# A change to a kernel

A Trainium2 kernel in raw Bass. Each change is traced through the code before it is run; then its result is given, and at the end why.

## The inputs

From the reference program:

~~~python
kernel_name = 'mk_conv_attn_hybrid_d4_conv_nchw128_0f295e'
~~~

The reference program's inputs, by name, type and shape:

~~~text
x: float32 [16, 128, 28, 28]
L0_conv_W: float32 [128, 128, 3, 3]
L1_conv_w1: float32 [128, 128, 3, 3]
L1_conv_w2: float32 [128, 128, 3, 3]
L1_conv_gamma1: float32 [128]
L1_conv_beta1: float32 [128]
L1_conv_mean1: float32 [128]
L1_conv_var1: float32 [128]
L1_conv_gamma2: float32 [128]
L1_conv_beta2: float32 [128]
L1_conv_mean2: float32 [128]
L1_conv_var2: float32 [128]
L2_attn_W: float32 [128, 128]
L2_attn_v: float32 [128]
L2_ffn_router_w: float32 [128, 8]
L2_ffn_router_b: float32 [8]
L2_ffn_expert_w: float32 [8, 128, 128]
L2_ffn_expert_b: float32 [8, 128]
L3_attn_W: float32 [384, 128]
L3_attn_b: float32 [384]
L3_ffn_sigma: float32 [16]
L3_ffn_phi: float32 [4096, 16]
L3_ffn_M_u: float32 [4, 3, 128, 128]
L3_ffn_M_phi_plus: float32 [4, 16, 128, 128]
L3_ffn_M_phi_minus: float32 [4, 16, 128, 128]
L3_ffn_log_weights: float32 [4]
L3_ffn_gumbel: float32 [4]
~~~

## The kernel

This version passes the check below. Parts that the changes do not touch are left out, as marked.

~~~python
from contextlib import ExitStack
import numpy as np
import concourse.bass as bass
from concourse import mybir
F32 = mybir.dt.float32
BF16 = mybir.dt.bfloat16
ALU = mybir.AluOpType
ACT = mybir.ActivationFunctionType
AX = mybir.AxisListType
RMAX = bass.bass_isa.ReduceOp.max
C = 128; HW = 28; T = HW * HW; PW = HW + 2; HALF = T // 2; ROWS = HW // 2
TAPS = 9; RING = 4; ROUND = 1.5 * 2.0 ** 23; LEVELS = 15.0
# ... lines 13 to 17 left out
BLOCKED = T // 128 * 128
natural = lambda a: a.rearrange("p (q r) -> p r q", q=4)
natural3 = lambda a: a.rearrange("p (t q r) -> p t r q", q=4, r=32)
# ... lines 21 to 25 left out
        at = {FIRST_MERGED + int((k + g / 4) * (steps - FIRST_MERGED - 6) / MERGED): r for k, r in enumerate(sorted(rows))}
# ... lines 27 to 60 left out
def conv_layers(nc, ai, x1, NP):
    with ExitStack() as ctx:
        sb = lambda n, s, d=F32: ctx.enter_context(nc.sbuf_tensor("c_" + n, s, d))
        pb = lambda n, s, d=F32: ctx.enter_context(nc.psum_tensor("c_" + n, s, d))
# ... lines 65 to 75 left out
        ring = sb("ring", [128, RING, 4, 2 * T])
        stats = sb("stats", [128, 2, 2, 6]); mv = sb("mv", [128, 2, 2]); gmv = sb("gmv", [128, 2, 2]); pad = sb("pad", [128, 2])
# ... lines 78 to 111 left out
        def _(sp):
# ... lines 113 to 122 left out
            def one_pair(p, buf, first, last, pp=None):
                if not last:
                    wait(sp, s_x1, 4 * p)
                    wait(sp, s_x, 16 * p + 16)
                    sp.dma_start(xin2[:, 1 - buf], ai["x"][bass.ds(p + 1, 1)].rearrange("a i c t -> c (a i) t")).then_inc(s_x, 16)
# ... lines 128 to 132 left out
        def _(pool):
# ... lines 134 to 141 left out
            pool.affine_select(out=onehot[:, :], in_=onehot[:, :], compare_op=ALU.not_equal, fill=1.0, base=-31, pattern=[[1, 63]], channel_multiplier=0).then_inc(s_pool, 1)
            g3 = group_avg[:, :].rearrange("p (g k) -> p g k", k=4)
            pool.affine_select(out=g3, in_=g3, compare_op=ALU.is_ge, fill=0.0, base=0, pattern=[[-4, 32], [0, 4]], channel_multiplier=1).then_inc(s_pool, 1)
            pool.wait_ge(s_pool, 9)
            pool.affine_select(out=g3, in_=g3, compare_op=ALU.is_ge, fill=0.0, base=3, pattern=[[4, 32], [0, 4]], channel_multiplier=-1).then_inc(s_pool, 1)
# ... lines 147 to 150 left out
        def _(pe):
# ... lines 152 to 159 left out
            def conv(out, w, src, im, h, done):
# ... lines 161 to 205 left out
        def _(act):
# ... lines 207 to 209 left out
            act.activation(w0_neg[:, :, :], w0[:, :, :], ACT.Copy, scale=-1.0).then_inc(s_wact, 1)
# ... lines 211 to 217 left out
            def tail(d):
                for c in range(4):
                    yield AT_A1[c]
                    wait(act, s_c1, 4 * d + c + 1)
                    act.activation(act1[:, c, :], pst[:, c % 3, 0:HALF], ACT.Relu, scale=bn_q[:, 0:1], bias=bn_shift[:, 0:1]).then_inc(s_a1, 1)
# ... lines 223 to 243 left out
        def _(dve):
            class Chain:
                n = 0; turn = None
                def do(self, ins): self.n += 1; ins.then_inc(s_v, 1)
                def sync(self): dve.wait_ge(s_v, self.n if self.turn is None else conv_layers.K * self.turn + self.n)
# ... lines 249 to 261 left out
            k.link(dve.tensor_scalar(wmax_all[:, :], wmax_all[:, :], 2.0, None, ALU.mult))
            k.link(dve.reciprocal(wscale[:, :], wmax_all[:, :]))
            for q, wq in enumerate((wq1, wq2)):
                k.link(dve.tensor_scalar(wq[:, :, :], wq[:, :, :], wscale[:, q:q + 1], 0.5, ALU.mult, ALU.add))
                k.link(dve.tensor_scalar(wq[:, :, :], wq[:, :, :], LEVELS, ROUND, ALU.mult, ALU.add))
                k.link(dve.tensor_scalar(wq[:, :, :], wq[:, :, :], ROUND, 2.0, ALU.subtract, ALU.mult))
# ... lines 268 to 270 left out
            k.link(dve.tensor_tensor(bn_scale[:, :], bn[:, 0:2], bn_std[:, :], ALU.mult))
            k.link(dve.tensor_tensor(bn_shift[:, :], bn[:, 4:6], bn_scale[:, :], ALU.mult))
            k.link(dve.tensor_tensor(bn_shift[:, :], bn[:, 2:4], bn_shift[:, :], ALU.subtract))
            k.link(dve.tensor_scalar(bn_q[:, 0:1], bn_scale[:, 0:1], 1.0 / LEVELS, None, ALU.mult))
            k.link(dve.tensor_scalar(bn_q[:, 1:2], bn_scale[:, 1:2], 1.0 / LEVELS ** 2, None, ALU.mult))
            dve.wait_ge(s_pool, 10)
            def normalize(q, buf):
                xin, xn = xin2[:, buf], xn2[:, buf]
                for im in range(2):
                    for h in range(2):
                        yield AT_GN["stats"] + 2 * im + h
                        if im == 0 and h == 0: wait(dve, s_x, 16 * q + 16)
                        k.do(dve.bn_stats(stats[:, im, h, :], xin[:, im, h * HALF:(h + 1) * HALF]))
                yield AT_GN["aggr"]
                k.sync()
                k.do(dve.memset(pad[:, 0:1], 0.0))
                for im in range(2):
                    dve.bn_aggr(mv[:, im, :], stats[:, im, :, :]).then_inc(s_stat, 1)
# ... lines 289 to 293 left out
                dve.tensor_tensor(dev2[:, :], dev[:, :], dev[:, :], ALU.mult).then_inc(s_dev, 1)
# ... lines 295 to 301 left out
                for im in range(2):
                    yield AT_GN["xn"] + 2 * im
                    dve.tensor_scalar(xn[:, im, 1:1 + HW, 1:1 + HW], plane(xin[:, im, :]), gmv[:, im, 0:1], grstd[:, im:im + 1], ALU.subtract, ALU.mult).then_inc(s_xn, 1)
# ... lines 305 to 308 left out
            def box_sums(p, buf):
                xn = xn2[:, buf]
# ... lines 311 to 321 left out
            def distance_read(d, buf):
                yield AT_X1
                for c in range(4):
# ... lines 325 to 328 left out
                    dve.scalar_tensor_tensor(out=rows(x1p, im, h), in0=plane(acc[:, c, 0:HALF]), scalar=-2.0, in1=plane(xin2[:, buf, im, h * HALF:(h + 1) * HALF]), op0=ALU.mult, op1=ALU.add).then_inc(s_x1, 1)
            def quant(d, c):
# ... lines 331 to 333 left out
                k.do(dve.tensor_scalar(act1[:, c, :], act1[:, c, :], 1.0, LEVELS, ALU.min, ALU.mult))
# ... lines 335 to 339 left out
            def result(d, c):
# ... lines 341 to 343 left out
                dve.scalar_tensor_tensor(out=plane(tmp[:, c, :]), in0=plane(pst[:, (c + 1) % 3, 0:HALF]), scalar=bn_q[:, 1:2], in1=rows(x1p, im, h), op0=ALU.mult, op1=ALU.add).then_inc(s_accr, 1)
# ... lines 345 to 349 left out
                k.do(dve.tensor_scalar(tmp[:, c, :], tmp[:, c, :], 1.0, LEVELS, ALU.min, ALU.mult))
# ... lines 351 to 353 left out
                if h == 1:
# ... lines 355 to 358 left out
                    dve.tensor_scalar(natural3(x1o[:, im, 0:BLOCKED]), both[:, 0:BLOCKED].rearrange("p (t r q) -> p t r q", r=32, q=4), 1.0 / LEVELS, None, ALU.mult).then_inc(s_o, 1)
                    dve.tensor_scalar(x1o[:, im, BLOCKED:T], both[:, BLOCKED:T], 1.0 / LEVELS, None, ALU.mult).then_inc(s_o, 1)
            def tail(d): return [quant(d, c) for c in range(4)] + [result(d, c) for c in range(4)]
            seen = {}
            def one_pair(p, buf, first, last, pp=None):
                if pp is not None and k.turn is None: k.turn = pp; seen["at"] = k.n
                if pp is None and k.turn is not None:
                    K = k.n - seen["at"]
                    assert K == conv_layers.K, K
                    k.turn = None; k.n = seen["at"] + K * ((NP - 2) // 2)
                tracks = [box_sums(p, buf)]
                if not first: tracks = [distance_read(p - 1, 1 - buf)] + tracks + tail(p - 1)
                if not last: tracks.append(normalize(p + 1, 1 - buf))
                xn = xn2[:, buf]
                def body(done):
                    wait(dve, s_xn, 2 * p + 2)
                    for s, step in enumerate(DISTANCE):
                        wait(dve, s_free, NSTEP * p + s + 1 - RING)
                        for g in range(4):
                            kind, tap, r, e = step[g]
                            if e == "vec":
                                dve.tensor_scalar(tile4(ring[:, s % RING, g, :]), window(xn, tap), w0[:, tap, 4 * r + g:4 * r + g + 1], 0.0, ALU.subtract, ALU.max).then_inc(s_tv, 1)
                        for g in range(4):
                            kind, tap, r, e = step[g]
                            if kind == "merged":
                                wait(dve, s_ta, ACT_UP[-1] * p + ACT_UP[s])
                                for im in range(2):
                                    half = plane(ring[:, s % RING, g, T * im:T * (im + 1)])
                                    dve.scalar_tensor_tensor(out=half, in0=xn[:, im, TAP_B // 3:TAP_B // 3 + HW, TAP_B % 3:TAP_B % 3 + HW], scalar=w0[:, TAP_B, 4 * r + g:4 * r + g + 1], in1=half, op0=ALU.max, op1=ALU.add).then_inc(s_tv, 1)
# ... lines 388 to 392 left out
            if k.turn is not None: raise AssertionError
conv_layers.K = 56
NT = 7
TOK_ROWS = [128] * 6 + [16]
TAIL = TOK_ROWS[-1]
TP = 128 * NT
RINGS = 5
EXPERTS = 8
NK = 16
SEG = [(196, 392), (98, 196), (49, 98), (0, 49)]
HALVES = [((196, 392), [0]), ((0, 196), [1, 2, 3])]
QUART = HALF // 2
WIDE = [(0, 384), (384, T)]
ORDER = [0, 4, 1, 3, 2, 5, 6]
POS = {blk: pos for pos, blk in enumerate(ORDER)}
STEPS = {0: 32, 4: 16, 1: 32, 3: 16, 2: 32, 5: 7}
# ... lines 409 to 415 stand in the diff
LN_EPS = 1e-5
# ... lines 417 to 428 stand in the diff
    for r in step_rows(blk, k):
        first = 4 * r if blk < 5 else 4 * PER_STEP[blk] * k
        out.append((r, first, wd - first, o)); o += 4 * (wd - first)
    return out
def filled_at(blk, k):
    r, first, w, o = pieces(blk, k)[-1]
    return o + 4 * w
def step_rows(blk, k):
# ... lines 437 to 439 left out
assert len(SLOTS) == NS and NS % RINGS == 0
SLOT = max(filled_at(*slot) for slot in SLOTS)
# ... lines 442 to 444 left out
LEAD_DVE = RINGS - 1
LEAD_ACT = 3
USES = ["m2", "out2", "m3", "out3", "m4", "out4", "m5", "out5", "m6", "out6",
        "fill0a", "fill0b", "m0", "out0", "fill1a", "fill1b", "m1", "out1",
        "x0", "x1", "t0", "t1", "w0", "w1"]
USE = {name: j + 1 for j, name in enumerate(USES)}
OLD_USES = USE["out6"]; NEXT_USES = 6
GROUP = 4
BATCHES = {min(GROUP * B + GROUP - 1, NS - 1) for B in range((NS + GROUP - 1) // GROUP)}
# ... lines 454 to 475 stand in the diff
AT_MIX = [2, 34, 66, 98]
def token_layers(nc, ai, x1, out_dram, NI):
    mixd = nc.dram_tensor("mix_scratch", (2 * NK, 128, 4, 128), F32, kind="Internal").ap()
    with ExitStack() as ctx:
        sb = lambda n, s, d=F32: ctx.enter_context(nc.sbuf_tensor("t_" + n, s, d))
        pb = lambda n, s, d=F32: ctx.enter_context(nc.psum_tensor("t_" + n, s, d))
        sem = lambda n: ctx.enter_context(nc.semaphore("t_" + n))
        TW = HALF + 1
        WORK = FILTS * 2 * TW + MIXES * 512 + 2048 + UTS * HALF + T
        work = sb("filter_work", [128, WORK])
        mixu = sb("mixu", [128, 4, 3, 128])
        ident = sb("ident", [128, 128]); causal = sb("causal", [128, 128]); causal6 = sb("causal6", [128, TAIL]); half = sb("half", [128, 128]); same = sb("same", [128, 32]); vhot = sb("vhot", [128, 63]); vcol = sb("vcol", [128, 1])
# ... lines 488 to 493 left out
        stats = sb("stats", [128, NT, 6]); mv = sb("mv", [128, NT, 2]); var = sb("var", [128, NT]); rstd = sb("rstd", [128, NT])
        small = sb("small", [128, 64]); pad = sb("pad", [128, 8]); corner = sb("corner", [128, TAIL * TAIL])
        S = sb("S", [128, NT, TP]); ring = sb("ring", [128, RINGS, SLOT]); ET = sb("ET", [128, NT, 128]); ones = sb("ones", [128, 128]); diag = sb("diag", [128, 128])
        ATw = sum(T - 128 * i for i in range(NT)); ATp = ATw + TP - T
        DW = T + TP + NT * 129 + ATp
# ... lines 499 to 509 left out
        toep = carve([FILTS, 2, TW]); mixr = carve([MIXES, 4, 128]); U2 = carve([2, 2, 4, 128]); UT = carve([UTS, HALF]); res = carve([T])
        carve = carver(work, WORK)
        mp = carve([NK, 128]); mrun = carve([NK, 2, 128])
        msum = mp
        carve = carver(side, DW)
        mm_ = carve([NK, 128]); mdif = carve([NK, 128]); mu = carve([3, 128])
        carve = carver(side, DW)
        logit = carve([NT, 8]); prob = carve([NT, 8]); gt = carve([NT, 8, 8]); eq = carve([NT, 8, 8]); gateT = carve([TP], 8)
        carve = carver(side, DW)
        qT = carve([T]); kT = carve([TP]); vaug = carve([NT, 129]); AT = carve([ATp])
        assert NT * 144 + TP <= 2 * T + NT * 129 + TP - T
# ... lines 521 to 529 stand in the diff
        s_credit = sem("scored"); s_mrun = sem("mix_summed")
        s_fmade = sem("soft_bank_written"); s_fread = sem("soft_bank_read")
        dch = sem("vec_chain")
        x_in = Ev("x_in", 16)
        lnv = Ev("ln_var", 3); lns = Ev("ln_rstd", 3); lnB = Ev("ln_out", 3); pBT = Ev("ln_turned", 3); eBT = Ev("ln_channels", 4)
        lnv0 = Ev("ln0_var", 1); lns0 = Ev("ln0_rstd", 1); lnB0 = Ev("ln0_out", 1); tok_in = Ev("tokens_ready", 2)
        sums = Ev("sums", SUMS[-1]); th = Ev("tanhs", NS); csum = Ev("corner_sum", 1); cth = Ev("corner_tanh", 1); pK = Ev("corner_scored", 1)
        Sev = Ev("scores_out", 18); mx = Ev("row_max", 7); ex = Ev("exps", 7)
        pL = Ev("logits", 1); sub8 = Ev("logits_less_max", 1); exp8 = Ev("logits_exp", 1); gate = Ev("gates", 1); pGT = Ev("gates_turned", 1); eGT = Ev("gates_turned_out", 1)
# ... lines 539 to 541 left out
        pU = Ev("times_turned", 2); eU = Ev("times", 1); pR = Ev("rest_turned", 1); eR = Ev("rest", 2); pF = Ev("old_turned", 4); eF = Ev("old_filled", 4); pC = Ev("filtered", 64); eC = Ev("filtered_out", 64); pZ = Ev("mixed", 64)
# ... lines 543 to 546 left out
        def W(e, ev, k, b):
            v = ev.k * b + k
            if not isinstance(v, int) or v > 0:
                e.wait_ge(ev.s, v)
# ... lines 551 to 555 left out
        def scored(pos):
            return sum(3 if blk < 5 else 2 if blk == 5 else 1 for blk in ORDER[:pos + 1])
        assert scored(6) == Sev.k
# ... lines 559 to 582 left out
        def _(sp):
# ... lines 584 to 589 left out
            def load_x(b, p):
                W(sp, sums, 1, b - 1)
                sp.dma_start(proj2[:, p, 0:T], x1[bass.ds(b, 1)].rearrange("a c t -> c (a t)")).then_inc(x_in.s, 16)
# ... lines 593 to 602 left out
            def store(d):
                W(sp, out_ready, 2, d)
                sp.dma_start(out_dram[bass.ds(d, 1)].rearrange("a c t -> c (a t)"), res).then_inc(stored.s, 16)
            def load_mix(d):
                def filters(j):
                    half, n = divmod(2 * j, 2 * NK)
                    cols = HALVES[half][0][1] + 1
# ... lines 610 to 612 left out
                for m in range(4 * NK):
                    half, n = divmod(m, 2 * NK)
                    m0, m1 = HALVES[half][1][0], HALVES[half][1][-1] + 1
# ... lines 616 to 633 left out
        def _(pool):
            pool.memset(ident[:, :], 0.0).then_inc(s_pc, 1)
            pool.memset(vhot[:, :], 0.0).then_inc(s_pc, 1)
# ... lines 637 to 639 left out
            pool.memset(proj2[:, :, T:TP], 0.0).then_inc(s_pc, 1)
            pool.memset(side[:, :], 0.0).then_inc(s_pc, 1)
            pool.memset(S[:, :, T:TP], 0.0).then_inc(s_pc, 1)
            pool.memset(S[:, 6, 768:T], 0.0).then_inc(s_pc, 1)
# ... lines 644 to 647 left out
            pool.affine_select(out=ident[:, :], in_=ident[:, :], compare_op=ALU.not_equal, fill=1.0, base=0, pattern=[[-1, 128]], channel_multiplier=1).then_inc(s_pc, 1)
            pool.affine_select(out=vhot[:, :], in_=vhot[:, :], compare_op=ALU.not_equal, fill=1.0, base=-31, pattern=[[1, 63]], channel_multiplier=0).then_inc(s_pc, 1)
            pool.affine_select(out=causal6[:, :], in_=causal6[:, :], compare_op=ALU.is_ge, fill=0.0, base=0, pattern=[[1, TAIL]], channel_multiplier=-1).then_inc(s_pc, 1)
            pool.affine_select(out=lower[:, :, :], in_=lower[:, :, :], compare_op=ALU.is_gt, fill=0.0, base=0, pattern=[[1, 8], [-1, 8]], channel_multiplier=0).then_inc(s_pc, 1)
# ... lines 652 to 655 left out
            for q in range(4):
                pool.memset(S[:, q, 0:128], 1.0).then_inc(s_pc, 1)
            pool.wait_ge(s_pc, 20)
            for q in range(4):
                pool.affine_select(out=S[:, q, 0:128].rearrange("p (q r) -> p q r", q=4), in_=S[:, q, 0:128].rearrange("p (q r) -> p q r", q=4), compare_op=ALU.is_ge, fill=0.0, base=127 * q, pattern=[[1, 4], [4, 32]], channel_multiplier=-4).then_inc(s_pc, 1)
# ... lines 661 to 669 left out
        def _(pe):
# ... lines 671 to 679 left out
            def next_image(b, p, i):
                tok, nrm, proj = tok2[:, p], nrm2[:, p], proj2[:, p]
                parts = (range(0, 4), range(4, 7))
                for h in range(2):
# ... lines 684 to 686 left out
                    transposes(lambda t: proj[:, 128 * t:128 * t + 128], lambda t: psF[:, 128 * (t - 4 * h):128 * (t - 4 * h) + 128], s_fmade, parts[h])
                for h in range(2):
# ... lines 689 to 691 left out
                    transposes(lambda t: nrm[:, t, 0:128], lambda t: psF[:, 128 * (t - 4 * h):128 * (t - 4 * h) + 128], s_fmade, parts[h])
                for h, (lo, hi) in enumerate(WIDE):
                    yield AT_NEXT["w"][h]
                    bank(f"w{h}", b)
                    pe.matmul(psF[:, 0:hi - lo], wa[:, :], proj[:, lo:hi], start=True, stop=True).then_inc(s_fmade, 1)
            def fill(name, blk, b, ts):
                bank(name, b)
                transposes(lambda t: S[:, blk, 128 * t:128 * t + 128], lambda t: psF[:, 128 * (t - ts[0]):128 * (t - ts[0]) + 128], s_fmade, ts)
            def spread_max(name, blk, b, d):
                R = TOK_ROWS[blk]
                W(pe, mx, blk + 1, d)
                bank(name, b)
                pe.matmul(psF[:, 0:R], ones[0:R, :], diag[0:R, 0:R], start=True, stop=True).then_inc(s_fmade, 1)
            def attend(name, blk, b, d, nrm):
                R = TOK_ROWS[blk]
                W(pe, ex, blk + 1, d)
                bank(name, b)
                for t in tiles:
                    ins = pe.matmul(psF[0:R, 0:129], ET[0:TOK_ROWS[t], t, 0:R], nrm[0:TOK_ROWS[t], t, :], start=(t == 0), stop=(t == 6))
                ins.then_inc(s_fmade, 1)
            def soft_old(blk, b, d, nrm):
                at = AT_OLD[blk]
                if blk < 6:
                    yield at["fill"]
                    W(pe, Sev, scored(POS[blk]), d)
                    if blk == 2: W(pe, eU, 0, d)
                    W(pe, eF, blk - 2, d)
                    transposes(lambda t: S[:, blk, 128 * t:128 * t + 128], lambda t: psB[:, 128 * (t - blk):128 * (t - blk) + 128], pF.s, range(blk, NT))
# ... lines 720 to 723 left out
            def soft_new(blk, b, nrm):
                at = AT_NEW[blk]
                yield at["fill"][0]
                W(pe, Sev, scored(POS[blk]), b)
                fill(f"fill{blk}a", blk, b, range(blk, blk + 4))
                yield at["fill"][1]
                fill(f"fill{blk}b", blk, b, range(blk + 4, NT))
# ... lines 731 to 734 left out
            def after(d):
                def ln(L):
                    W(pe, lnB, L + 1, d)
                    transposes(lambda t: nrmA[:, t, :], lambda t: psB[:, 128 * t:128 * t + 128], pBT.s)
                yield AT_LN[0]["turn"]
# ... lines 740 to 744 left out
                for t in tiles:
                    ins = pe.matmul(psB[:, 8 * t:8 + 8 * t], nrmT[:, 128 * t:128 * t + 128], rw[:, :], start=True, stop=True)
                ins.then_inc(pL.s, 1)
                yield AT_MOE["turn"]
                W(pe, gate, 1, d)
                transposes(lambda t: prob[:, t, :], lambda t: psB[0:8, 128 * t:128 * t + 128], pGT.s)
                yield AT_MOE["bias"]
                W(pe, eGT, 1, d)
                for t in tiles:
                    ins = pe.matmul(psB[:, 128 * t:128 * t + 128], gateT[:, 128 * t:128 * t + 128], eb[:, :], start=True, stop=True)
                ins.then_inc(pEB.s, 1)
                for i in range(14):
# ... lines 757 to 760 left out
                    pe.matmul(psB[:, 512 * h:512 * h + 512], nrmT[:, 128 * t:128 * t + 128], ew[:, 512 * h:512 * h + 512], start=True, stop=True).then_inc(pY.s, 1)
                yield AT_LN[1]["turn"]
                ln(1)
                for a, at in ((0, AT_LIN["q"]), (1, AT_LIN["k"])):
# ... lines 765 to 767 left out
                    for h in range(2):
                        ins = pe.matmul(psB[:, 512 * h:512 * h + HALF], wqkv[:, 128 * a:128 * a + 128], nrmT[:, HALF * h:HALF * (h + 1)], start=True, stop=True)
                    ins.then_inc(pQ.s, 1)
                yield AT_LIN["v"]
                W(pe, zm, 2, d)
                for t in tiles:
                    ins = pe.matmul(psB[:, 128 * t:128 * t + 128], nrmT[:, 128 * t:128 * t + 128], wqkv[:, 256:384], start=True, stop=True)
                ins.then_inc(pV.s, 1)
                for i in tiles:
                    yield AT_LIN["a"][i]
                    wd = T - 128 * i
# ... lines 779 to 781 left out
                    o = 0 if wd > 512 else 512 * (i % 2)
                    for c0 in range(0, wd, 512):
                        c1 = min(wd, c0 + 512)
                        ins = pe.matmul(psB[:, o + c0:o + c1], kT[:, 128 * i:128 * i + 128], qT[:, 128 * i + c0:128 * i + c1], start=True, stop=True)
                    ins.then_inc(pAT.s, 1)
                for t in tiles:
                    yield AT_LIN["n"][t]
                    if t == 0: W(pe, eAT, 7, d)
                    if t >= 2: W(pe, eN, t - 1, d)
                    for i in range(t + 1):
                        ins = pe.matmul(psB[:, 512 * (t % 2):512 * (t % 2) + 129], AT[:, ATo[i] + 128 * (t - i):ATo[i] + 128 * (t - i) + 128], vaug[:, i, :], start=(i == 0), stop=(i == t))
                    ins.then_inc(pN.s, 1)
                yield AT_LN[2]["turn"]
                ln(2)
            last_old = lambda d: NI - 1 if isinstance(d, int) and d == NI - 1 else d + 1
            def turn_u(d):
                yield AT_STU["u"]
                W(pe, eBT, 4, d)
                for par in range(2):
                    for i in range(4):
                        c0 = 2 + par + 256 * i
                        ins = pe.transpose(psB[:, 512 * par + 128 * i:512 * par + 128 * i + 128], nrmU[:, c0:c0 + 255:2], ident[:, :])
                    ins.then_inc(pU.s, 1)
            def spectral(d, p):
                U = U2[:, p]
                sums2 = lambda lo, hi, t0: psZ[:, :, lo - t0:hi - t0]
                def turn_res():
                    W(pe, eU, 1, d)
                    W(pe, eF, 4, last_old(d))
                    transposes(lambda t: tokA[:, t, :], lambda t: psB[:, 128 * t:128 * t + 128], pR.s)
                def autoregressive(half):
                    (t0, t1), branches = HALVES[half]
                    W(pe, out_ready, half, d)
                    for j in range(3):
                        for s in branches:
                            lo, hi = SEG[s]
                            c0 = 2 - j + 2 * lo
                            pe.matmul(sums2(lo, hi, t0), mixu[:, s, j, :], nrmU[:, c0:c0 + 2 * (hi - lo)].rearrange("p (t a) -> p a t", a=2), start=(j == 0 and s == branches[0]), stop=False, skip_group_check=True)
                def conv(u):
                    j, par = divmod(u, 2)
# ... lines 822 to 829 stand in the diff
                    for i in tiles_in:
                        c0 = max(t0, 128 * i)
                        ins = pe.matmul(out[:, :, c0 - t0:t1 - t0], U[:, src, i, :], toep[:, j % FILTS, :, 1 - shift + c0 - 128 * i:1 - shift + t1 - 128 * i],
                                        start=(i == 0), stop=(i == tiles_in[-1]), skip_group_check=True)
                    ins.then_inc(pC.s, 1)
                def mixin(m):
                    j, f = divmod(m, 2)
                    half, n = divmod(m, 2 * NK)
                    (t0, t1), branches = HALVES[half]
                    W(pe, mix_in[m % MIXES], 16 * (m // MIXES + 1), d)
                    W(pe, eC, 2 * j + 2, d)
                    for s in branches:
                        lo, hi = SEG[s]
                        ins = pe.matmul(sums2(lo, hi, t0), mixr[:, m % MIXES, s, :], UT[:, 2 * j % UTS:2 * j % UTS + 2, QUART * f + lo - t0:QUART * f + hi - t0],
                                        start=False, stop=(n == 2 * NK - 1), skip_group_check=True)
                    ins.then_inc(pZ.s, 1)
                todo = [(AT_STU["res"], 0, turn_res, ())]
                todo += [(AT_STU["ar"][half], 1, autoregressive, (half,)) for half in range(2)]
                for u in range(4 * NK):
                    todo += [(AT_STU["conv"][u], 3, conv, (u,)), (AT_STU["mix"][u], 2, mixin, (u,))]
                for at, _, part, args in sorted(todo, key=lambda x: x[:2]):
                    yield at
                    if part is conv and args == (0,): W(pe, eU, 1, d)
                    part(*args)
            def one_pass(b, p, bb=None):
                tracks = []
                if not no(b, 0):
                    tracks += [soft_old(blk, b, b - 1, nrm2[:, 1 - p]) for blk in range(2, 7)]
                tracks += [soft_new(blk, b, nrm2[:, p]) for blk in range(2)]
                if not no(b, NI - 1): tracks.append(next_image(b, 1 - p, b + 1))
                if not no(b, 0): tracks += [after(b - 1), turn_u(b - 1)]
# ... lines 861 to 882 stand in the diff
                run([soft_old(blk, NI, NI - 1, nrm2[:, 1]) for blk in range(2, 7)] + [after(NI - 1), turn_u(NI - 1), spectral(NI - 2, 0)], alone)
                run([spectral(NI - 1, 1)], alone)
            passes(pe, lambda: run([next_image(-1, 0, 0)], alone), one_pass, last)
        @block.scalar
        def _(act):
            act.wait_ge(s_set, 2)
            act.activation(sm8[:, 4:8], sm8[:, 0:4], ACT.Exp).then_inc(s_setp, 1)
            act.activation(sg[:, :], sg[:, :], ACT.Sqrt).then_inc(s_setp, 1)
            act.wait_ge(s_setp, 2)
            act.activation(sg[:, :], sg[:, :], ACT.Sqrt).then_inc(s_setp, 1)
            def next_image(b, p):
                proj = proj2[:, p]
                for h, (lo, hi) in enumerate(((0, 512), (512, T))):
                    yield AT_NEXT["tev"][h]
                    act.wait_ge(s_fmade, use(f"t{h}", b))
                    act.activation(proj[:, lo:hi], psF[:, 0:hi - lo], ACT.Copy).then_inc(s_fread, 1)
                for h, (lo, hi) in enumerate(WIDE):
                    yield AT_NEXT["wev"][h]
                    act.wait_ge(s_fmade, use(f"w{h}", b))
                    if h: act.activation(proj[:, BLOCKED:T], psF[:, 384:hi - lo], ACT.Copy)
                    act.activation(proj[:, lo:lo + 384].rearrange("p (t r q) -> p t r q", r=32, q=4), natural3(psF[:, 0:384]), ACT.Copy).then_inc(s_fread, 1)
            def in_order(dst, done):
                act.activation(dst[:, 0:BLOCKED].rearrange("p (t r q) -> p t r q", r=32, q=4), natural3(psB[:, 0:BLOCKED]), ACT.Copy).then_inc(done.s, 1)
                act.activation(dst[:, BLOCKED:T], psB[:, BLOCKED:T], ACT.Copy).then_inc(done.s, 1)
            def soft(blk, b, at):
                yield at["exp"]
                R = TOK_ROWS[blk]
                act.wait_ge(s_fread, use(f"m{blk}", b))
                act.activation(ET[:, :, 0:R], ET[:, :, 0:R], ACT.Exp).then_inc(ex.s, 1)
            def after(d):
                def ln(L):
                    W(act, pBT, L + 1, d)
                    if L < 2: act.activation(nrmT[:, :], psB[:, 0:TP], ACT.Copy).then_inc(eBT.s, 1)
                    else: in_order(nrmU[:, 2:2 + T], eBT)
                yield AT_LN[0]["evac"]
                ln(0)
                yield AT_MOE["exp"]
                W(act, sub8, 1, d)
                act.activation(prob[:, :, :], logit[:, :, :], ACT.Exp).then_inc(exp8.s, 1)
                yield AT_MOE["evac"]
                W(act, pGT, 1, d)
                act.activation(gateT[:, :], psB[0:8, 0:TP], ACT.Copy).then_inc(eGT.s, 1)
                yield AT_LN[1]["evac"]
                ln(1)
                for a, at in ((0, AT_LIN["eq"]), (1, AT_LIN["ek"])):
# ... lines 928 to 930 left out
                yield AT_LN[2]["evac"]
                ln(2)
            def turn_u(d, p):
                yield AT_STU["uev"]
                W(act, pU, 2, d)
                act.activation(U2[:, p], psB[:, :].rearrange("p (a b c) -> p a b c", a=2, b=4), ACT.Copy).then_inc(eU.s, 1)
            def spectral(d):
                def residual():
                    W(act, pR, 1, d)
                    W(act, stored, 0, d)
                    in_order(res, eR)
                for u in range(4 * NK):
                    at = AT_STU["conved"][u]
                    if u and AT_STU["conved"][u - 1] < AT_STU["resev"] <= at:
                        yield AT_STU["resev"]
                        residual()
# ... lines 947 to 953 stand in the diff
                tracks += [soft(blk, b, AT_NEW[blk]) for blk in range(2)]
                if not no(b, NI - 1): tracks.append(next_image(b, 1 - p))
                if not no(b, 0): tracks += [after(b - 1), turn_u(b - 1, 1 - p)]
                if not no(b, 0) and not no(b, 1): tracks.append(spectral(b - 2))
                def body(step):
                    for st, (blk, k) in enumerate(SLOTS):
                        n = filled_at(blk, k)
                        W(act, sums, SUMS[st], b)
                        act.activation(ring[:, st % RINGS, 0:n], ring[:, st % RINGS, 0:n], ACT.Tanh).then_inc(th.s, 1)
                        step(st - LEAD_ACT)
                    W(act, csum, 1, b)
                    act.activation(corner[:, :], corner[:, :], ACT.Tanh).then_inc(cth.s, 1)
# ... lines 966 to 971 left out
        def _(dve):
            class Chain:
                n = 0; turn = None
                def do(self, ins): self.n += 1; ins.then_inc(dch, 1)
                def sync(self): dve.wait_ge(dch, self.n if self.turn is None else token_layers.K * self.turn + self.n)
# ... lines 977 to 980 left out
            dve.tensor_scalar(vhot[:, :], vhot[:, :], vcol[:, 0:1], None, ALU.mult).then_inc(s_set, 1)
            for q in range(4):
                c.do(dve.tensor_copy(causal[32 * q:32 * q + 32, :], S[32 * q:32 * q + 32, q, 0:128]))
            c.link(dve.tensor_reduce(same[:, :], ident[:, :].rearrange("p (q r) -> p r q", q=4), AX.X, ALU.add))
            c.link(dve.tensor_scalar(half[:, :].rearrange("p (r q) -> p r q", q=4), same[:, :].unsqueeze(2).to_broadcast([128, 32, 4]), -0.5, 1.0, ALU.mult, ALU.add))
# ... lines 986 to 992 left out
            c.link(dve.tensor_scalar(soft_w, soft_w, sm8[:, 10:11], None, ALU.mult))
# ... lines 994 to 996 left out
            for i in range(4):
                c.link(dve.tensor_tensor(hard[:, i:i + 1], hard[:, i:i + 1], rem, ALU.mult))
# ... lines 999 to 1001 left out
            for i in range(4):
                c.do(dve.tensor_scalar(coef[:, i, :], sg[:, :], hard[:, i:i + 1], None, ALU.mult))
            c.sync()
            def mix_setup():
                for i in range(4):
# ... lines 1007 to 1011 left out
                    if i == 0:
                        c.do(dve.tensor_scalar(mixu[:, 0, :, :], mu, hard[:, 0:1], None, ALU.mult))
                    else:
                        flat = lambda a: a.rearrange("p a b -> p (a b)")
                        c.do(dve.scalar_tensor_tensor(out=flat(mixu[:, i, :, :]), in0=flat(mu), scalar=hard[:, i:i + 1], in1=flat(mixu[:, i - 1, :, :]), op0=ALU.mult, op1=ALU.add))
# ... lines 1017 to 1020 left out
                    for k in range(NK):
                        if k % 2 == 0: yield at + 1 + k // 2
                        for eo, m in enumerate((msum, mdif)):
                            dst = mrun.rearrange("p a b c -> p (a b) c")[:, NK * eo + k, :]
                            if i == 0:
                                c.do(dve.tensor_scalar(dst, m[:, k, :], coef[:, 0, k:k + 1], None, ALU.mult))
                            else:
                                c.do(dve.scalar_tensor_tensor(out=dst, in0=m[:, k, :], scalar=coef[:, i, k:k + 1], in1=dst, op0=ALU.mult, op1=ALU.add))
                    c.sync()
                    dve.memset(pad[:, 6:7], 0.0).then_inc(s_mrun, 1)
                    dve.wait_ge(s_mrun, i + 1)
            def evac(blk, b):
                wd = width(blk)[0]
# ... lines 1034 to 1045 stand in the diff
                    evac(blk, b)
            def last_evacs(d):
                yield -1
                evac(5, d); evac(6, d)
            def filled(name, blk, b, lo, hi):
                dve.wait_ge(s_fmade, use(name, b))
                cols = slice(128 * blk, 128 * blk + 128)
                o = 0
                if lo == blk:
                    c.do(dve.tensor_tensor(S[:, blk, cols], S[:, blk, cols], psF[:, 0:128], ALU.add))
                    o = 128; lo += 1
                dve.tensor_copy(S[:, lo:hi, cols], psF[:, o:o + 128 * (hi - lo)].rearrange("p (t c) -> p t c", c=128)).then_inc(s_fread, 1)
            def rowmax(blk, d):
                R = TOK_ROWS[blk]
                W(dve, Sev, scored(POS[blk]), d)
                c.do(dve.tensor_reduce(small[0:R, blk:blk + 1], S[0:R, blk, 0:T], AX.X, ALU.max, negate=True))
            def max_diagonal(blk):
                R = TOK_ROWS[blk]
                c.sync()
                dve.tensor_scalar(diag[0:R, 0:R], ident[0:R, 0:R], small[0:R, blk:blk + 1], None, ALU.mult).then_inc(mx.s, 1)
            def less_max(name, blk, b):
                R = TOK_ROWS[blk]
                dve.wait_ge(s_fmade, use(name, b))
                dve.tensor_tensor(ET[:, :, 0:R], S[:, :, 128 * blk:128 * blk + R], psF[:, 0:R].unsqueeze(1).to_broadcast([128, NT, R]), ALU.add).then_inc(s_fread, 1)
            def add_attended(name, blk, b, tok):
                R = TOK_ROWS[blk]
                dve.wait_ge(s_fmade, use(name, b))
                c.link(dve.reciprocal(small[0:R, 16 + blk:17 + blk], psF[0:R, 128:129]))
                dve.scalar_tensor_tensor(out=tok[0:R, blk, :], in0=psF[0:R, 0:128], scalar=small[0:R, 16 + blk:17 + blk], in1=tok[0:R, blk, :], op0=ALU.mult, op1=ALU.add).then_inc(s_fread, 1)
            def old_filled(blk, d):
                W(dve, pF, blk - 1, d)
                cols = slice(128 * blk, 128 * blk + 128)
                c.do(dve.tensor_tensor(S[:, blk, cols], S[:, blk, cols], psB[:, 0:128], ALU.add))
                dve.tensor_copy(S[:, blk + 1:NT, cols], psB[:, 128:128 * (NT - blk)].rearrange("p (t c) -> p t c", c=128)).then_inc(eF.s, 1)
            def soft_end(at, blk, b, tok):
                yield at["diag"]
                max_diagonal(blk)
                yield at["sub"]
# ... lines 1084 to 1086 left out
            def soft_old(blk, b, d, tok):
                at = AT_OLD[blk]
                if blk < 6:
                    yield at["filled"]
                    old_filled(blk, d)
                yield at["rowmax"]
                W(dve, eF, min(blk - 1, 4), d)
                c.sync()
                rowmax(blk, d)
                yield from soft_end(at, blk, b, tok)
            def soft_new(blk, b, tok):
                at = AT_NEW[blk]
                yield at["filled"][0]
                filled(f"fill{blk}a", blk, b, blk, blk + 4)
                yield at["filled"][1]
                filled(f"fill{blk}b", blk, b, blk + 4, NT)
                yield at["rowmax"]
                dve.wait_ge(s_fread, use(f"fill{blk}b", b))
                c.sync()
                rowmax(blk, b)
                yield from soft_end(at, blk, b, tok)
            def ln(at, tok, nrm, d, k, evs, free):
                ready, rooted, done = evs
                yield at["stats"]
                free()
                for t in tiles: c.do(dve.bn_stats(stats[:, t, :], tok[:, t, :]))
                yield at["aggr"]
                c.sync()
                c.do(dve.memset(pad[:, 0:1], 0.0))
                for t in tiles: c.do(dve.bn_aggr(mv[:, t, :], stats[:, t, :]))
                c.sync()
                dve.tensor_scalar(var[:, :], mv[:, :, 1], LN_EPS, None, ALU.add).then_inc(ready.s, 1)
                yield at["norm"]
                W(dve, rooted, k, d)
                for t in tiles:
                    ins = dve.tensor_scalar(nrm[:, t, 0:128], tok[:, t, :], mv[:, t, 0:1], rstd[:, t:t + 1], ALU.subtract, ALU.mult)
# ... lines 1123 to 1125 left out
            def next_image(b, p, i):
# ... lines 1127 to 1129 left out
                dve.tensor_copy(tok[:, 0:4, :], psF[:, 0:512].rearrange("p (t c) -> p t c", c=128)).then_inc(s_fread, 1)
                yield AT_NEXT["tok"][1]
                dve.wait_ge(s_fmade, use("x1", b))
                dve.tensor_copy(tok[:, 4:7, :], psF[:, 0:384].rearrange("p (t c) -> p t c", c=128)).then_inc(s_fread, 1)
# ... lines 1134 to 1137 left out
            def after(d, b, p):
# ... lines 1139 to 1146 left out
                pl = psB[:, 0:56].rearrange("p (t e) -> p t e", e=8)
# ... lines 1148 to 1155 left out
                c.link(dve.tensor_tensor(prob[:, :, :], prob[:, :, :], bc(small[:, 32:39]), ALU.mult))
# ... lines 1157 to 1159 left out
                c.link(dve.tensor_tensor(eq[:, :, :, :], other, mine, ALU.is_equal))
                c.link(dve.tensor_tensor(eq[:, :, :, :], eq[:, :, :, :], lower[:, :, :].unsqueeze(1).to_broadcast([128, NT, 8, 8]), ALU.mult))
                c.link(dve.tensor_tensor(gt[:, :, :, :], gt[:, :, :, :], eq[:, :, :, :], ALU.add))
# ... lines 1163 to 1165 left out
                c.link(dve.tensor_tensor(prob[:, :, :], prob[:, :, :], logit[:, :, :], ALU.mult))
                c.link(dve.tensor_reduce(small[:, 40:47], prob[:, :, :], AX.X, ALU.add))
                c.link(dve.reciprocal(small[:, 40:47], small[:, 40:47]))
                dve.tensor_tensor(prob[:, :, :], prob[:, :, :], bc(small[:, 40:47]), ALU.mult).then_inc(gate.s, 1)
# ... lines 1170 to 1172 left out
                dve.tensor_tensor(tokA[:, :, :], tok[:, :, :], psB[:, 0:TP].rearrange("p (t c) -> p t c", c=128), ALU.add).then_inc(eEB.s, 1)
                W(dve, gate, 1, d)
                W(dve, eEB, 1, d)
                for i in range(14):
                    yield AT_MOE["added"][i]
                    t, h = i // 2, i % 2
                    R = TOK_ROWS[t]
                    W(dve, pY, i + 1, d)
                    if i: W(dve, eY, i, d)
                    for e in range(4):
                        ins = dve.scalar_tensor_tensor(out=tokA[0:R, t, :], in0=psB[0:R, 512 * h + 128 * e:512 * h + 128 * e + 128], scalar=prob[0:R, t, 4 * h + e:4 * h + e + 1], in1=tokA[0:R, t, :], op0=ALU.mult, op1=ALU.add)
# ... lines 1184 to 1190 left out
                for a, at_z, at_out in ((0, AT_LIN["zq"], AT_LIN["qout"]), (1, AT_LIN["zk"], AT_LIN["kout"])):
# ... lines 1192 to 1194 left out
                    dve.tensor_scalar(zmin, zq, 0.0, None, ALU.min).then_inc(zm.s, 1)
                    yield at_out
                    W(dve, zexp, a + 1, d)
                    dve.scalar_tensor_tensor(out=(qT, kT[:, 0:T])[a], in0=zq, scalar=0.0, in1=zmin, op0=ALU.max, op1=ALU.add).then_inc(qk.s, 1)
# ... lines 1199 to 1204 left out
                for i in tiles:
                    yield AT_LIN["apart"][i]
                    wd = T - 128 * i; R = TOK_ROWS[i]
# ... lines 1208 to 1215 left out
                for t in tiles:
                    yield AT_LIN["npart"][t]
                    R = TOK_ROWS[t]; o = 512 * (t % 2)
# ... lines 1219 to 1221 left out
                    dve.scalar_tensor_tensor(out=tokA[0:R, t, :], in0=psB[0:R, o:o + 128], scalar=small[0:R, 48 + t:49 + t], in1=tokA[0:R, t, :], op0=ALU.mult, op1=ALU.add).then_inc(eN.s, 1)
# ... lines 1223 to 1226 left out
            def spectral_out(d, half):
# ... lines 1228 to 1232 left out
                dve.tensor_tensor(r2, r2, psZ, ALU.add).then_inc(out_ready.s, 1)
            seen = {}
            def one_pass(b, p, bb=None):
# ... lines 1236 to 1251 left out
                def body(step):
                    dve.wait_ge(s_fread, use("w1", b - 1))
                    for st, (blk, k) in enumerate(SLOTS):
                        v = NS * b + st + 1 - RINGS
                        if not isinstance(v, int) or v > 0: dve.wait_ge(s_credit, v)
                        if blk < 5:
                            for r, first, w, o in pieces(blk, k):
                                for q in range(4):
                                    i = 128 * blk + first + q
                                    dve.tensor_scalar(ring[:, st % RINGS, o + q * w:o + (q + 1) * w], proj[:, 128 * blk + first:T], proj[:, i:i + 1], None, ALU.add).then_inc(sums.s, 1)
# ... lines 1262 to 1268 left out
                    dve.tensor_tensor(corner[:, :].rearrange("p (a b) -> p a b", a=TAIL), pj.unsqueeze(1).to_broadcast([128, TAIL, TAIL]), pj.unsqueeze(2).to_broadcast([128, TAIL, TAIL]), ALU.add).then_inc(csum.s, 1)
# ... lines 1270 to 1317 left out
~~~

## The check

Each version is built for the chip and then run in the instruction-level simulator with its race detector on. The run must end, and the outputs must be finite and agree with the reference within bounds. A version can fail by a data race, a semaphore race, a deadlock, NaN or inf, wrong values, a read of memory that it has not written, or a refusal by the build. The simulator fills memory that was never written with NaN and refuses most reads of bytes that still belong to an earlier tile. The race detector takes semaphore waits and drains, with what follows from them, as order. Queue order serves between TensorE's matmuls and transposes, except in the row-tile case below; on another engine it does not order a compute instruction's write after an earlier compute instruction's read, whatever the distance. It also counts as data races, when nothing orders them, two engines on one PSUM bank and 32-partition quadrant, reads included; two matmuls from different row tiles of one tiling mode into one bank and quadrant; and two Pool instructions in which different Q7 cores both read or both write the same 16 partitions, the cores being counted from each operand's start partition. A wait on an engine's compute instruction covers its earlier compute instructions. Most reads of SBUF or PSUM bytes last written under another tensor's name are refused, padding included.

## Change 1, to the kernel above

~~~diff
--- before.py
+++ after.py
@@ -409,7 +409,7 @@
 PER_STEP = {0: 1, 4: 2, 1: 1, 3: 2, 2: 1, 5: 5}
 START = {blk: sum(STEPS[o] for o in ORDER[:POS[blk]]) for blk in ORDER}
 NS = START[6]
-CORNER_AT = 480
+NARROW_AT = 784; CORNER_AT = 928
 MIXES = 4
 FILTS = 4
 UTS = 4
@@ -417,12 +417,9 @@
 def width(blk):
     wd = T - 128 * blk
     n = 2 if wd > 512 else 1
-    return wd, n, wd // n
-def buffer_of(blk):
-    return 0 if width(blk)[1] == 2 else 1
+    return wd, n, min(wd, 512)
 def first_position(blk):
-    wd, n, w = width(blk)
-    return 512 - w if n == 2 else 0
+    return NARROW_AT if blk == 5 else 0
 def pieces(blk, k):
     wd = width(blk)[0]
     out = []; o = 0
@@ -454,22 +451,22 @@
 def batch(B, rank):
     return min(GROUP * B + GROUP - 1, NS - 1) + rank
 FIRST, EARLY, MIX, LATE, SECOND = 0.0, 0.1, 0.3, 0.5, 0.8
-AT_EVAC = 1
+AT_EVAC = -1
 AT_OLD = {2: dict(fill=batch(0, EARLY), filled=3, rowmax=3, diag=3, m=batch(1, EARLY), sub=7, exp=8, out=batch(2, EARLY), add=11),
           3: dict(fill=batch(0, LATE), filled=4, rowmax=6, diag=10, m=batch(2, LATE), sub=12, exp=13, out=batch(3, EARLY), add=15),
-          4: dict(fill=batch(1, EARLY), filled=7, rowmax=11, diag=14, m=batch(3, LATE), sub=16, exp=17, out=batch(4, EARLY), add=19),
-          5: dict(fill=batch(1, LATE), filled=8, rowmax=15, diag=18, m=batch(4, LATE), sub=20, exp=21, out=batch(5, EARLY), add=23),
+          4: dict(fill=batch(1, LATE), filled=8, rowmax=11, diag=14, m=batch(3, LATE), sub=16, exp=17, out=batch(4, EARLY), add=19),
+          5: dict(fill=batch(2, EARLY), filled=11, rowmax=15, diag=18, m=batch(4, LATE), sub=20, exp=21, out=batch(5, EARLY), add=23),
           6: dict(rowmax=17, diag=22, m=batch(5, LATE), sub=24, exp=25, out=batch(6, EARLY), add=27)}
 AT_NEW = {0: dict(fill=[batch(9, EARLY), batch(9, LATE)], filled=[39, 40], rowmax=41, diag=41, m=batch(10, EARLY), sub=43, exp=44, out=batch(11, EARLY), add=47),
           1: dict(fill=[batch(20, LATE), batch(21, EARLY)], filled=[84, 87], rowmax=88, diag=88, m=batch(22, EARLY), sub=91, exp=92, out=batch(23, EARLY), add=95)}
 AT_LN = [dict(stats=28, aggr=30, norm=32, turn=batch(8, EARLY), evac=35), dict(stats=80, aggr=82, norm=84, turn=batch(21, EARLY), evac=87),
-         dict(stats=117, aggr=118, norm=120, turn=batch(30, EARLY), evac=123)]
+         dict(stats=120, aggr=121, norm=123, turn=batch(31, EARLY), evac=127)]
 AT_MOE = dict(logits=batch(9, EARLY), bias_add=39, exp=40, rank=41, rank2=42, gate=43, turn=batch(11, EARLY), evac=47, bias=batch(12, EARLY), bias_used=51,
               y=[batch(13 + i // 2, (EARLY, LATE)[i % 2]) for i in range(14)], added=[4 * (13 + i // 2) + 3 + i % 2 for i in range(14)])
-AT_LIN = dict(q=batch(22, EARLY), zq=91, eq=92, qout=93, k=batch(22, LATE), zk=92, ek=93, kout=94, v=batch(23, EARLY), vout=95,
-              a=[batch(24 + i // 4, (EARLY, EARLY, LATE, LATE)[i % 4]) for i in (0, 2, 4, 6, 7, 8, 9)], apart=[99, 100, 103, 104, 104, 107, 107],
-              n=[batch(27 + t // 4, (EARLY, EARLY, LATE, LATE)[t % 4]) for t in range(7)], npart=[111, 111, 112, 112, 115, 115, 116])
-AT_STU = dict(u=batch(31, EARLY), uev=127, res=batch(3, LATE), resev=16, conv=[batch(u // 2, (FIRST, SECOND)[u % 2]) for u in range(64)], conved=[4 * (u // 2) + (3, 5)[u % 2] for u in range(64)],
+AT_LIN = dict(q=batch(22, EARLY), zq=91, eq=92, qout=93, k=batch(23, EARLY), zk=95, ek=96, kout=97, v=batch(24, EARLY), vout=99,
+              a=[batch(24, LATE), batch(25, EARLY), batch(25, LATE), batch(26, EARLY), batch(26, EARLY), batch(26, LATE), batch(26, LATE)], apart=[100, 103, 104, 107, 107, 108, 108],
+              n=[batch(27, LATE), batch(27, LATE), batch(28, EARLY), batch(28, EARLY), batch(28, LATE), batch(28, LATE), batch(29, EARLY)], npart=[112, 112, 115, 115, 116, 116, 119])
+AT_STU = dict(u=batch(32, EARLY), uev=131, res=batch(3, LATE), resev=16, conv=[batch(u // 2, (FIRST, SECOND)[u % 2]) for u in range(64)], conved=[4 * (u // 2) + (3, 5)[u % 2] for u in range(64)],
               mix=[batch(1 + m // 2, MIX) for m in range(64)], ar=[batch(1, EARLY), batch(17, EARLY)], out=[68, 1])
 AT_NEXT = dict(x=[batch(24, EARLY), batch(24, LATE)], tok=[99, 100], ln=dict(stats=101, aggr=103, norm=105), t=[batch(27, EARLY), batch(27, LATE)], tev=[111, 112],
                w=[batch(28, EARLY), batch(28, LATE)], wev=[115, 116])
@@ -521,9 +518,8 @@
         zq, zmin = AT[:, 0:T], AT[:, T:2 * T]
         nrmA = AT[:, 0:TP].rearrange("p (t c) -> p t c", c=128)
         ATo = [sum(T - 128 * k for k in range(i)) for i in range(NT)]
-        psS = pb("psS", [128, 2, 2, 512]); psF = pb("psF", [128, 512]); psC = pb("psC", [128, 512]); psB = pb("psB", [128, 1024])
-        flatS = psS.rearrange("p a h w -> p (a h w)")
-        psZ = psS[:, 1, 1, 0:HALF].rearrange("p (a t) -> p a t", a=2)
+        psS = pb("psS", [128, 1024]); psZ_bank = pb("psZ", [128, 512]); psF = pb("psF", [128, 512]); psC = pb("psC", [128, 2, 512]); psB = pb("psB", [128, 1024])
+        psZ = psZ_bank[:, 0:HALF].rearrange("p (a t) -> p a t", a=2)
         class Ev:
             def __init__(self, name, k): self.s = sem(name); self.k = k
         s_ld = sem("weights_loaded"); s_br = sem("branch_loaded"); s_brf = sem("branch_used"); s_mst = sem("mix_stored"); s_pc = sem("pool_chain"); s_set = sem("vec_setup"); s_setp = sem("act_setup")
@@ -822,8 +818,8 @@
                     half, n = divmod(2 * j, 2 * NK)
                     (t0, t1), _ = HALVES[half]
                     if par == 0: W(pe, filt_in[j % FILTS], 16 * (j // FILTS + 1), d)
-                    W(pe, eC, u, d)
-                    out = psC[:, 0:HALF].rearrange("p (f t) -> p f t", f=2)
+                    W(pe, eC, u - 1, d)
+                    out = psC[:, u % 2, 0:HALF].rearrange("p (f t) -> p f t", f=2)
                     tiles_in = [i for i in range(4) if 128 * i < t1]
                     src = par if n < NK else 1 - par
                     shift = 1 if (n >= NK and par == 0) else 0
@@ -861,22 +857,22 @@
                 if not no(b, 0) and not no(b, 1): tracks.append(spectral(b - 2, p))
                 def body(step):
                     for st, (blk, k) in enumerate(SLOTS):
-                        buf = buffer_of(blk); pos = POS[blk]
-                        if k == 0: W(pe, Sev, (scored(4) - Sev.k, 0)[pos] if pos < 2 else scored(pos - 2), b)
+                        pos = POS[blk]
+                        if k == 0: W(pe, Sev, scored(4) - Sev.k if pos == 0 else scored(min(pos, 4) - 1), b)
                         wd, nch, w = width(blk)
-                        at = 1024 * buf + first_position(blk)
+                        at = first_position(blk)
                         W(pe, th, st + 1, b)
                         for r, first, wr, o in pieces(blk, k):
                             for lo, hi in ((4 * r, w), (w, wd))[0:nch]:
                                 for q in range(4):
                                     c = o + q * wr - first
-                                    ins = pe.matmul(flatS[32 * q:32 * q + 32, at + lo:at + hi], vhot[:, 31 - r:63 - r], ring[:, st % RINGS, c + lo:c + hi],
+                                    ins = pe.matmul(psS[32 * q:32 * q + 32, at + lo:at + hi], vhot[:, 31 - r:63 - r], ring[:, st % RINGS, c + lo:c + hi],
                                                     start=(r == 0), stop=(r == 31), skip_group_check=True)
                         ins.then_inc(s_credit, 1)
                         if st in BATCHES: step(st + 0.99)
                     W(pe, cth, 1, b)
                     for r in range(TAIL):
-                        ins = pe.matmul(psS[0:32, 1, 0, CORNER_AT:CORNER_AT + TAIL], vhot[:, 31 - r:63 - r], corner[:, TAIL * r:TAIL * (r + 1)], start=(r == 0), stop=(r == TAIL - 1), skip_group_check=True)
+                        ins = pe.matmul(psS[0:32, CORNER_AT:CORNER_AT + TAIL], vhot[:, 31 - r:63 - r], corner[:, TAIL * r:TAIL * (r + 1)], start=(r == 0), stop=(r == TAIL - 1), skip_group_check=True)
                     ins.then_inc(pK.s, 1)
                 run(tracks, body)
             def last():
@@ -947,7 +943,7 @@
                     yield at
                     W(act, pC, u + 1, d)
                     W(act, pZ, u // 2 * 2 - 2, d)
-                    act.activation(UT[:, u % UTS, :], psC[:, 0:HALF], ACT.Copy).then_inc(eC.s, 1)
+                    act.activation(UT[:, u % UTS, :], psC[:, u % 2, 0:HALF], ACT.Copy).then_inc(eC.s, 1)
             def one_pass(b, p, bb=None):
                 tracks = []
                 if not no(b, 0): tracks += [soft(blk, b, AT_OLD[blk]) for blk in range(2, 7)]
@@ -1034,12 +1030,12 @@
                 if blk < 5: dve.wait_ge(s_credit, NS * b + START[blk] + STEPS[blk])
                 else: W(dve, pK, 1, b)
                 if blk == 6:
-                    dve.tensor_copy(S[0:TAIL, 6, BLOCKED:T], psS[0:TAIL, 1, 0, CORNER_AT:CORNER_AT + TAIL]).then_inc(Sev.s, 1)
+                    dve.tensor_copy(S[0:TAIL, 6, BLOCKED:T], psS[0:TAIL, CORNER_AT:CORNER_AT + TAIL]).then_inc(Sev.s, 1)
                 else:
-                    o = 1024 * buffer_of(blk) + first_position(blk); c0 = 128 * blk; c1 = c0 + 128
-                    dve.tensor_tensor(natural(S[:, blk, c0:c1]), flatS[:, o:o + 128].rearrange("p (r q) -> p r q", q=4), half[:, :].rearrange("p (r q) -> p r q", q=4), ALU.mult).then_inc(Sev.s, 1)
-                    if blk < 5: dve.tensor_copy(natural3(S[:, blk, c1:BLOCKED]), flatS[:, o + 128:o + BLOCKED - c0].rearrange("p (t r q) -> p t r q", r=32, q=4)).then_inc(Sev.s, 1)
-                    dve.tensor_copy(S[:, blk, BLOCKED:T], flatS[:, o + BLOCKED - c0:o + wd]).then_inc(Sev.s, 1)
+                    o = first_position(blk); c0 = 128 * blk; c1 = c0 + 128
+                    dve.tensor_tensor(natural(S[:, blk, c0:c1]), psS[:, o:o + 128].rearrange("p (r q) -> p r q", q=4), half[:, :].rearrange("p (r q) -> p r q", q=4), ALU.mult).then_inc(Sev.s, 1)
+                    if blk < 5: dve.tensor_copy(natural3(S[:, blk, c1:BLOCKED]), psS[:, o + 128:o + BLOCKED - c0].rearrange("p (t r q) -> p t r q", r=32, q=4)).then_inc(Sev.s, 1)
+                    dve.tensor_copy(S[:, blk, BLOCKED:T], psS[:, o + BLOCKED - c0:o + wd]).then_inc(Sev.s, 1)
             def evacs(b):
                 for blk in ORDER[:5]:
                     yield START[blk] + STEPS[blk] + AT_EVAC
~~~

### Trace

1. Inventory of the diff.
   - `CORNER_AT` goes 480 → 928, and `NARROW_AT = 784` is new.
   - `width` returns `min(wd, 512)`, `buffer_of` goes, and `first_position` is 784 for block 5 and 0 otherwise.
   - `AT_EVAC` goes 1 → -1, and several schedule positions (fills of old blocks 4 and 5, third LN, linear attention, `u`) move later.
   - `psS` shrinks to `[128, 1024]`, `psZ_bank` is new, and `psC` becomes `[128, 2, 512]`.
   - `conv` waits for `eC` at `u - 1` and writes `psC[:, u % 2]`; ACT reads the same half.
   - The PE body has a new `Sev` wait and uses `psS` at `first_position`; the corner matmuls write `psS[0:32, 928:944]`.
   - `evac` reads `psS` at the new offsets.

2. PSUM space. In 2 KiB banks: `psS` 2, `psZ` 1, `psF` 1, `psC` 2, `psB` 2. The sum is 8, which is what one core has. Each matmul must stay in one bank: blocks 0, 1 and 2 (wd 784, 656, 528) are cut at 512, blocks 3 and 4 end at 400 and 272, block 5 covers 784 to 928, and the corner covers 928 to 944. All are legal. `psS` bank 0 is columns 0 to 511 and bank 1 is 512 to 1023.

3. `psC` double buffer. `W(pe, eC, u - 1, d)` with `psC[:, u % 2, 0:HALF]`: u=0 in a pass d>0 waits 64d-1, which covers u=62 of the previous pass, the last reader of half 0. u=1 waits 64d, covering u=63. u=5 waits 64d+4, covering u=3. u=63 waits 64d+62, covering u=61. ACT reads half u%2 after `W(act, pC, u + 1, d)`. Each half sits in its own bank, so the neighbouring conv and evacuation do not meet. This place is sound.

4. `psZ`. It now owns a bank, where before it shared the old `psS` allocation. PE writes it in `autoregressive` with `start=(j == 0 and s == branches[0])`, gated by `out_ready`, and DVE reads it in `spectral_out`. No other tensor occupies the bank. The first branch clears the bank's bits and later ones overwrite or add, as before.

5. Could the single score buffer deadlock? Block starts are START = 0, 32, 48, 80, 96, 128 and NS=135. The evacuation of block 0 sits at 31. Taking the printed `LEAD_DVE = 4` as the offset of `step` (that DVE line is left out), DVE reaches it around st=35. Sums at st=35 need `s_credit` ≥ NS·b + 31, and PE gives 32 credits before block 4 stops it on `Sev`. The evacuation waits 32 credits, so it goes through. The old +1 would have needed credit 33 first. No cycle appears here.

6. `Sev` targets. `scored` gives 3, 6, 9, 12, 15, 17, 18 for positions 0 to 6, so `scored(4) - Sev.k` = -3. The new expression gives:
   - pos 0: 18b-3, so blocks 0, 4, 1, 3, 2 of the previous image are out;
   - pos 1: 18b+3; pos 2: 18b+6; pos 3: 18b+9; pos 4: 18b+12, so each waits for the block before it;
   - pos 5 (block 5): `scored(min(5, 4) - 1)` = `scored(3)` = 12, so block 2 (pos 4) is not waited for.

7. Does block 5 meet block 2's evacuation? Block 2 has wd=528, o=0, c0=256. Its three reads are `psS[:, 0:128]`, `psS[:, 128:512]` and `psS[:, o + BLOCKED - c0:o + wd]` = `psS[:, 512:528]`. The last is in bank 1, on all 128 partitions. Block 5 writes `psS[32 * q:32 * q + 32, 784:928]` for q=0..3, also bank 1, all quadrants. The columns are disjoint, but the Trainium skill's PSUM page states that a collision goes by bank and 32-partition quadrant, disjoint columns included, and the check counts such a pair as a race.

8. Could another wait order them? Before slot 128 PE has `W(pe, th, 129, b)`, which rests on ACT's tanh of slot 128 and so on DVE's sums of slot 128. Block 2's evacuation stands at 96+32-1 = 127; with the lead of 4 it is issued around st=131, after sums for 128 to 131. Those sums need credits only up to NS·b+127. So `th` of slots 128 to 131 does not cover the read. In the other direction, `evac(2)` waits credit NS·b+128, which covers block 2's matmuls but not slot 128's.
   PE tracks at 127.99 wait on `lnB` (norm at 123, before the evacuation), on `eC` from ACT, and on `filt_in` and `mix_in` from SP's DMAs; none comes after the evacuation. PE's slot-128 writes and DVE's read of 512:528 stay unordered. This exists already in pass 0.

9. Same question at the image boundary. Block 0 of image b writes `psS[:, 512:784]` in bank 1 after 18b-3 only. Blocks 5 and 6 of image b-1 are read by `last_evacs` (`yield -1`) from 784:928 and 928:944, bank 1. With the lead these reads follow the sums of slots 0 to 3, so `th` of slot 0 does not cover them. That is a second unordered pair. Previously block 0 lived in banks 0 and 1 and block 5 in bank 2, so -3 sufficed.

10. `has_written`. Block 5's `start` at r=0 clears bank 1's bits after block 2's group is complete in PE order; the corner's `start` clears quadrant 0 after block 5 is complete. Only bits are cleared, so the values stand. No wrong sum follows.

11. Shapes in `evac`: for block 5, o=784 and o + 768 - 640 = 912, so 912:928 makes 16 columns, matching `S[:, 5, 768:784]`. The corner copy has 16 columns on 16 partitions. DVE may read fp32 PSUM.

12. Weighing. Space, `psC`, `psZ`, shapes and the evacuation positions hold. The faults are step 8, certain in ordering terms and met in the first image, and step 9, met from the second. Both are bank-1 pairs of PE writes and DVE reads without order. The forecast is that the race detector reports a PSUM data race on `psS`.

Verdict before the run: it fails with a data race (chance of passing: 4 in 100).

### Result

The version failed with a data race.

~~~text
PsumBankConflict: PSUM bank conflict (core 0): PE WRITE(t_psS) and the earlier DVE READ(t_psS) both use PSUM bank 1, partitions 0-31, and nothing orders them: the earlier instruction is DVE instruction #7386 and engine PE is only synchronized with DVE instructions through #7380.
Prior Instruction I-53557 : DVE TensorCopy out=[dt.float32@t_S_set+2560:[[6272, 128], [1, 16]]] in=[dt.float32@t_psS_set+512:[[1024, 128], [1, 16]]]  update:S[t_scores_out]++1
Current Instruction I-35435 :  PE Matmult wait:S[t_tanhs]>=129 out=[dt.float32@t_psS_set+784:[[1024, 32], [1, 144]]] in=[dt.float32@t_ring_set+9552:[[15920, 128], [1, 144]], dt.float32@t_vhot_set+31:[[63, 128], [1, 32]]] start_tensor_calc=True stop_tensor_calc=False tile_size=(128, 32) tile_position=(0, 0) 
~~~

## Trying a fix

Step 8 found this: DVE #7386 is block 2's copy of `psS[:, 512:528]`; the PE matmul at `t_psS_set+784`, waiting only `t_tanhs` >= 129, is block 5's first in the same bank, with DVE covered only through #7380. Step 9's boundary pair needs the same cure.

~~~diff
--- before.py
+++ after.py
@@ -859,5 +859,5 @@
                     for st, (blk, k) in enumerate(SLOTS):
                         pos = POS[blk]
-                        if k == 0: W(pe, Sev, scored(4) - Sev.k if pos == 0 else scored(min(pos, 4) - 1), b)
+                        if k == 0: W(pe, Sev, scored(pos - 1) if pos else 0, b)
                         wd, nch, w = width(blk)
                         at = first_position(blk)
~~~

Block 5 now waits for 18b+15, past block 2's reads, and block 0 for 18b, past blocks 5 and 6 of the previous image. The new risk is a deadlock. With the likely lead of 4, evacuation 127 follows sums 131, which need only credit 127, and the boundary reads follow sums 3 of the next image, needing NS·b-1. PE has given those credits in both cases. A fault in the moved schedule, hidden so far, is the main remaining doubt. Chance of passing: 84 in 100.

The patched version passed the check.

The run confirms the patched `Sev` gates and shows no deadlock or hidden schedule fault; it does not test step 9's pair alone, and the patched version was not run on a chip. The patch cures the fault. It gives up the overlap of block 5's matmuls with block 2's copies, and of block 0's with `last_evacs`. `LEAD_DVE = RINGS - 1` is printed and is 4; that DVE's left-out stepping line uses it as its offset is inferred.

## Why change 1 failed

A PE write must be ordered after each earlier DVE read in its bank and quadrant, by a wait or by what follows from one; the columns do not matter. The Trainium skill's PSUM page gives that unit and measures error 1004 with wrong reads; on hardware it shows when the two accesses overlap in time. Before the change `scored(pos - 2)` also gave 12, but block 5 lay in bank 2 and block 2 in banks 0 and 1.

The trace in hindsight. Steps 6 to 8 decided it and hold: the gate value, the shared bank, and the `th` wait that does not cover the copy. Steps 5, 8 and 9 rest on the left-out DVE stepping line, taken as offset by `LEAD_DVE`; the result bears out step 8. The second pair, in step 9, is not in the message, so it is likely but was not run alone.

To carry over. When score buffers are merged into fewer PSUM banks, recompute for each block, the last ones and the image boundary included, whether the waits before its first matmul there, with what follows from them, cover every earlier read in the same bank and quadrant, even at disjoint columns.
